# A change to a kernel

A Trainium2 kernel in raw Bass. Each change is traced through the code before it is run; then its result is given, and at the end why.

## The inputs

The reference program's inputs, by name, type and shape:

~~~text
x: float32 [8, 96, 64, 64]
L0_conv_in_proj_w: float32 [384, 96]
L0_conv_conv_w: float32 [192, 1, 4]
L0_conv_conv_b: float32 [192]
L0_conv_x_proj_w: float32 [38, 192]
L0_conv_dt_proj_w: float32 [192, 6]
L0_conv_dt_proj_b: float32 [192]
L0_conv_A_log: float32 [192, 16]
L0_conv_D: float32 [192]
L0_conv_out_proj_w: float32 [96, 192]
L0_conv_ln_gamma: float32 [96]
L0_conv_ln_beta: float32 [96]
L1_attn_Wqkv: float32 [96, 288]
L1_attn_bqkv: float32 [288]
L1_attn_Wff: float32 [96, 96]
L1_attn_bff: float32 [96]
L1_ffn_W1: float32 [384, 96]
L1_ffn_b1: float32 [384]
L1_ffn_W2: float32 [96, 384]
L1_ffn_b2: float32 [96]
~~~

## The kernel

This version passes the check below. Parts that the changes do not touch are left out, as marked.

~~~python
import numpy as np
import concourse.bass as bass
from concourse import mybir
from contextlib import ExitStack
B, C, L = 8, 96, 4096
INNER, STATE, TAPS, RANK = 192, 16, 4, 6
HEADS, HIDDEN = 6, 384
T = 512
CH = L // T
HALO = TAPS - 1
QUADS = C // 32
HALVES = INNER // C
SUB = 8
KS = 32 // SUB
BLOCKS = INNER // SUB
TRIPLES = BLOCKS // QUADS
HBLK = BLOCKS // HALVES
NHC = 6
CLAMP = 20.0
LEAD = 2
def block_of(j):
    half, i = divmod(j, HBLK)
    return half, i % QUADS, i // QUADS
def build(nc, I, out):
    f32, f32r, f16 = mybir.dt.float32, mybir.dt.float32r, mybir.dt.float16
    fp8 = mybir.dt.float8e5
    ALU = mybir.AluOpType
    ACT = mybir.ActivationFunctionType
    AX = mybir.AxisListType
    ctx = ExitStack()
    with ctx:
        def sb(name, shape, dt=f32):
            return ctx.enter_context(nc.sbuf_tensor(name, shape, dt))
        def bank(name):
            return ctx.enter_context(nc.psum_tensor(name, [128, T], f32))
        def sem(name):
            return ctx.enter_context(nc.semaphore(name))
        class Progress:
            def __init__(self, name, per=1):
                self.sem, self.per = sem(name), per
            def at(self, k, n=None):
                return k * self.per + (LEAD * self.per + (self.per if n is None else n))
        h = sb("h", [128, BLOCKS, T])
        gx = [h[0:C, 0:CH, :], h[0:C, CH:2 * CH, :]]
        stage = h[:, 2 * CH:BLOCKS, :].rearrange("p k t -> p (k t)")
        cwb = stage[0:C, 0:768].rearrange("p (t c) -> p t c", c=INNER)
        wxm = stage[0:C, 768:768 + INNER]
# ... lines 48 to 51 left out
        wz = sb("wz", [C, INNER])
        wcv = sb("wcv", [C, TAPS, INNER])
        cb = sb("cb", [C, HALVES])
        dsk = sb("dsk", [C, HALVES])
# ... lines 56 to 61 left out
        selK = sb("selK", [128, KS, 128], f32r)
        sumsel = sb("sumsel", [128, KS, 32])
        A = sb("A", [128, BLOCKS])
# ... lines 65 to 92 left out
        cgs = sb("cgs", [C, 2])
        un = sb("un", [C, HALO + T])
        raw = sb("raw", [C, 4, T])
        xz = sb("xz", [C, 2, 4, T])
        st = sb("st", [128, T], f32r)
        Bb = sb("Bb", [128, 2, T])
        Cb = sb("Cb", [128, 2, T])
        xb = sb("xb", [C, HALVES, T])
        sp = sb("sp", [C, HALVES, T])
        dl, du = xb, sp
        rr = sb("rr", [C, 4, HALVES, T], f32r)
        sk = sb("sk", [128, 2, HALVES * QUADS, T], f32r)
        dbu = sb("dbu", [128, 2, T])
        hc = sb("hc", [128, NHC, T])
        yv = sb("yv", [C, HALVES, T])
        xq = sb("xq", [C, T])
        sq = sb("sq", [C, T])
        rs = sb("rs", [C, T])
        tq = sb("tq", [C, T])
        tT = sb("tT", [128, T // 128, C + 1])
        G = sb("G", [C + 1, C + 1])
        ga = sb("ga", [C + 1, C])
        gk = sb("gk", [C, C])
        gp = sb("gp", [C, C])
        MT = sb("MT", [C + 1, C])
        x1 = sb("x1", [C, T])
        x1s = nc.dram_tensor("x1s", (C, L), f32).ap()
# ... lines 120 to 126 left out
        Y, P, QA, QB = bank("Y"), bank("P"), bank("QA"), bank("QB")
        DA = [bank("DA0"), bank("DA1")]
        DU = [bank("DU0"), bank("DU1")]
# ... lines 130 to 138 left out
        x_in, xq_in = sem("x_in"), sem("xq_in")
        sk_in = [sem("sk_in0"), sem("sk_in1")]
        o_out, x1_out, x1_in = sem("o_out"), sem("x1_out"), sem("x1_in")
        normed = Progress("normed")
        gset = Progress("gset")
        front_mm = Progress("front_mm", 4)
        front_ev = Progress("front_ev", 4)
        silued = Progress("silued")
        back_mm = Progress("back_mm", 5)
        back_ev = Progress("back_ev", 5)
        rest_st = Progress("rest_st")
# ... lines 150 to 154 left out
        da_bc, du_bc = Progress("da_bc", BLOCKS), Progress("du_bc", BLOCKS)
        exp_done = Progress("exp_done", BLOCKS)
        tt_done = Progress("tt_done", BLOCKS)
        scanned = Progress("scanned", BLOCKS)
# ... lines 159 to 169 left out
        f_ln, f_rs, f_q8 = (Progress(n) for n in ("f_ln", "f_rs", "f_q8"))
        f_up, f_h16, f_hb, f_h8 = Progress("f_up", 3), Progress("f_h16", 3), Progress("f_hb", 3), Progress("f_h8")
# ... lines 172 to 178 left out
        def credit(eng, sems):
            for s in sems:
                eng.sem_inc(s.sem, LEAD * s.per)
        block = ctx.enter_context(nc.Block())
        def own_wait(eng):
            eng.sem_inc(passed, 1)
        EXP_LN = "natural_log_exp_and_others"
        STACK_IN = 16 * 4 * QUADS
        def batches(eng, batch):
            with eng.Fori(0, B - 1) as b:
                batch(b, True)
            batch(B - 1, False)
# ... lines 191 to 207 left out
        WEIGHTS_IN = 16 * len(weights)
        @block.sync
        def _(sp_eng):
# ... lines 211 to 217 left out
            def load_front(b, c, k):
                sp_eng.wait_ge(front_mm.sem, front_mm.at(k - 1))
                lo = 0 if c == 0 else HALO
                sp_eng.dma_start(un[:, HALO - lo:HALO + T],
                                 I["x"][b, :, c * T - lo:(c + 1) * T]).then_inc(x_in, 16)
            def load_post(b, c, k):
                sp_eng.wait_ge(post_dve.sem, post_dve.at(k - 1, 2))
                sp_eng.dma_start(xq[:, :], I["x"][b, :, c * T:(c + 1) * T]).then_inc(xq_in, 16)
            def keep_x1(k, c):
                sp_eng.wait_ge(post_dve.sem, post_dve.at(k, 2))
                sp_eng.dma_start(x1s[:, c * T:(c + 1) * T], x1[:, :]).then_inc(x1_out, 16)
            def stack(k, p):
                sp_eng.wait_ge(da_bc.sem, da_bc.at(k - 2))
                sp_eng.wait_ge(du_bc.sem, du_bc.at(k - 2))
                sp_eng.wait_ge(rest_done.sem, rest_done.at(k))
                sp_eng.wait_ge(round_done.sem, round_done.at(k))
                for v in range(4):
                    for q in range(QUADS):
                        sp_eng.dma_start(
                            sk[32 * v:32 * v + 32, p, q:HALVES * QUADS:QUADS, :].bitcast(f32),
                            rr[32 * q:32 * q + 32, v, :, :].bitcast(f32)).then_inc(sk_in[p], 16)
            load_front(0, 0, 0)
            load_front(0, 1, 1)
            stack(0, 0)
            def batch(b, more):
                for c in range(CH):
                    g = b * CH + c
                    if c + 2 < CH or more:
                        load_front(b + (c + 2) // CH, (c + 2) % CH, g + 2)
                    if c > 0:
                        load_post(b, c - 1, g - 1)
                        keep_x1(g - 1, c - 1)
                    if c + 1 < CH or more:
                        stack(g + 1, (c + 1) % 2)
                load_post(b, CH - 1, b * CH + CH - 1)
                keep_x1(b * CH + CH - 1, CH - 1)
                sp_eng.wait_ge(x1_out, b * (16 * CH) + 16 * (CH + 1))
                sp_eng.wait_ge(hc_done.sem, hc_done.at(b * CH + CH - 1))
                sp_eng.dma_start(x2, x1s.rearrange("c (k t) -> c k t", t=T)).then_inc(x1_in, 16)
                for c in range(CH):
                    k = b * CH + c
                    sp_eng.wait_ge(f_out.sem, f_out.at(k))
                    sp_eng.dma_start(out[b, :, c * T:(c + 1) * T], yo[:, :]).then_inc(o_out, 16)
# ... lines 261 to 263 left out
        def _(pool):
# ... lines 265 to 268 left out
            def clamp(k):
                pool.wait_ge(back_ev.sem, back_ev.at(k, 3))
                pool.wait_ge(rest_done.sem, rest_done.at(k - 1))
                pool.wait_ge(round_done.sem, round_done.at(k - 1))
                own_wait(nc.gpsimd)
                nc.gpsimd.tensor_scalar(sp[:, :, :], xb[:, :, :], CLAMP, None, ALU.min).then_inc(clamped.sem, 1)
            def product(g, j, p):
                pool.wait_ge(scanned.sem, scanned.at(g, j + 1))
                if j == 0:
                    pool.wait_ge(back_ev.sem, back_ev.at(g, 5))
                if j % QUADS == 0:
                    pool.wait_ge(summed.sem, summed.at(g, j // QUADS - NHC // QUADS + 1))
                nc.gpsimd.tensor_tensor(hc[:, j % NHC, :], h[:, j, :], Cb[:, p, :], ALU.mult)\
                    .then_inc(hc_done.sem, 1)
            clamp(0)
            def batch(b, more):
                for c in range(CH):
                    g = b * CH + c
                    for j in range(BLOCKS):
                        product(g, j, c % 2)
                        if j == 13 and (c + 1 < CH or more):
                            clamp(g + 1)
            batches(pool, batch)
        @block.scalar
        def _(act):
            credit(nc.scalar, by_act)
            act.wait_ge(w_in, WEIGHTS_IN)
            nc.scalar.preload_act_table_set(EXP_LN)
            nc.scalar.activation(A[:, :], A[:, :], ACT.Exp).then_inc(w_act, 1)
            act.wait_ge(w_act, 1)
            nc.scalar.mul(A[:, :], A[:, :], -1.0).then_inc(w_act, 1)
            act.wait_ge(g_dist, 1)
            nc.scalar.activation(gt[:, 0, :], QA[0:C, 0:B], ACT.Square).then_inc(g_sq, 1)
# ... lines 302 to 309 left out
            def set_batch(b):
                nc.scalar.copy(cgs[:, 0:1], gsc[:, bass.ds(b, 1)])
                nc.scalar.copy(cgs[:, 1:2], gsh[:, bass.ds(b, 1)]).then_inc(gset.sem, 1)
                act.wait_ge(gset.sem, gset.at(b))
            def norm(k, c, count):
                act.wait_ge(x_in, 16 * (count + 1))
                lo = HALO if c == 0 else 0
                if lo:
                    act.wait_ge(front_mm.sem, front_mm.at(k - 1))
                    nc.scalar.copy(un[:, 0:HALO], zero[0:C, 0:HALO])
                nc.scalar.activation(un[:, lo:], un[:, lo:], ACT.Identity, bias=cgs[:, 1:2],
                                     scale=cgs[:, 0:1]).then_inc(normed.sem, 1)
            def front_evac(k, n):
                act.wait_ge(front_mm.sem, front_mm.at(k, n + 1))
                if n == 0:
                    act.wait_ge(silued.sem, silued.at(k - 1))
                if n < 2:
                    nc.scalar.copy(raw[:, 2 + n, :], P[0:C, :]).then_inc(front_ev.sem, 1)
                else:
                    nc.scalar.activation(raw[:, n - 2, :], P[0:C, :], ACT.Identity,
                                         bias=cb[:, n - 2:n - 1]).then_inc(front_ev.sem, 1)
            def silu(k, p):
                act.wait_ge(front_ev.sem, front_ev.at(k))
                act.wait_ge(gated.sem, gated.at(k - 2))
                nc.scalar.activation(xz[:, p, :, :], raw[:, :, :], ACT.Silu).then_inc(silued.sem, 1)
                nc.scalar.preload_act_table_set(EXP_LN)
            def round_bcd(k):
                act.wait_ge(back_mm.sem, back_mm.at(k, 1))
                act.wait_ge(back_mm.sem, back_mm.at(k - 1))
                nc.scalar.copy(st[:, :], P[:, :]).then_inc(back_ev.sem, 1)
            def dt_evac(k, half):
                act.wait_ge(back_mm.sem, back_mm.at(k, 2 + half))
                act.wait_ge(rest_done.sem, rest_done.at(k - 1))
                nc.scalar.activation(xb[:, half, :], P[0:C, :], ACT.Identity,
                                     bias=dtb[:, half:half + 1]).then_inc(back_ev.sem, 1)
            def bc_evac(k, n, p):
                act.wait_ge(back_mm.sem, back_mm.at(k, 4 + n))
                if n == 0:
                    act.wait_ge(tt_done.sem, tt_done.at(k - 2))
                else:
                    act.wait_ge(hc_done.sem, hc_done.at(k - 2))
                nc.scalar.copy((Bb, Cb)[n][:, p, :], P[:, :]).then_inc(back_ev.sem, 1)
            def softplus(k):
                act.wait_ge(clamped.sem, clamped.at(k))
                nc.scalar.activation(sp[:, :, :], sp[:, :, :], ACT.Exp).then_inc(sp_exp.sem, 1)
                act.wait_ge(sp_exp.sem, sp_exp.at(k))
                nc.scalar.activation(sp[:, :, :], sp[:, :, :], ACT.Ln, bias=1.0).then_inc(sp_ln.sem, 1)
            def round_parts(k):
                act.wait_ge(delta_done.sem, delta_done.at(k))
                nc.scalar.copy(rr[:, 0, :, :], dl[:, :, :]).then_inc(round_done.sem, 1)
                act.wait_ge(du_done.sem, du_done.at(k))
                nc.scalar.copy(rr[:, 2, :, :], du[:, :, :]).then_inc(round_done.sem, 1)
            def exp_block(g, j):
                act.wait_ge(da_bc.sem, da_bc.at(g, j + 1))
                nc.scalar.activation(DA[j % 2][:, :], DA[j % 2][:, :], ACT.Exp,
                                     scale=A[:, j:j + 1]).then_inc(exp_done.sem, 1)
            def inv_std(k, n):
                act.wait_ge(post_mm.sem, post_mm.at(k, 2 + 2 * n))
                act.wait_ge(post_dve.sem, post_dve.at(k, 1) if n else post_dve.at(k - 1, 3))
                nc.scalar.activation(rs[:, :], QB[0:C, :], ACT.Ln, bias=epsn[0:C, :]).then_inc(post_ln.sem, 1)
                act.wait_ge(post_ln.sem, post_ln.at(k, n + 1))
                nc.scalar.activation(rs[:, :], rs[:, :], ACT.Exp, scale=-0.5).then_inc(post_act.sem, 1)
            def square(k, n):
                act.wait_ge(post_mm.sem, post_mm.at(k, 1 + 2 * n))
                act.wait_ge(post_mm.sem, post_mm.at(k, 2) if n else post_mm.at(k - 1, 4))
                nc.scalar.activation(sq[:, :], QA[0:C, :], ACT.Square).then_inc(post_act.sem, 1)
            def affine(k):
                act.wait_ge(post_dve.sem, post_dve.at(k, 1))
                nc.scalar.activation(tq[:, :], tq[:, :], ACT.Identity, bias=bet[:, :],
                                     scale=gam[:, :]).then_inc(post_act.sem, 1)
            def token_copy(k):
                act.wait_ge(post_mm.sem, post_mm.at(k, 5))
                act.wait_ge(post_mm.sem, post_mm.at(k - 1, 6))
                nc.scalar.copy(tT[:, :, 0:C], QB[:, 0:4 * C].rearrange("p (a c) -> p a c", c=C))\
                    .then_inc(post_act.sem, 1)
            set_batch(0)
            norm(0, 0, 0)
            for n in range(4):
                front_evac(0, n)
            silu(0, 0)
            norm(1, 1, 1)
            round_bcd(0)
            dt_evac(0, 0)
            dt_evac(0, 1)
            bc_evac(0, 0, 0)
            bc_evac(0, 1, 0)
            softplus(0)
            round_parts(0)
            for n in range(4):
                front_evac(1, n)
            def batch(b, more):
                for c in range(CH):
                    g = b * CH + c
                    back, front, post = c + 1 < CH or more, c + 2 < CH or more, c > 0
                    p = (c + 1) % 2
                    for j in range(BLOCKS):
                        exp_block(g, j)
                        if back:
                            if j == 6:
                                silu(g + 1, p)
                            if j == 9:
                                round_bcd(g + 1)
                            if j in (12, 13):
                                dt_evac(g + 1, j - 12)
                            if j in (14, 15):
                                bc_evac(g + 1, j - 14, p)
                            if j == 16:
                                softplus(g + 1)
                            if j == 19:
                                act.wait_ge(sk_in[c % 2], (b * (CH // 2) + (c // 2 + 1)) * STACK_IN)
                                round_parts(g + 1)
                        if front:
                            if j == 7:
                                if c + 2 == CH:
                                    set_batch(b + 1)
                                norm(g + 2, (c + 2) % CH, g + 2)
                            if j in (9, 10):
                                front_evac(g + 2, j - 9)
                            if j == 20:
                                front_evac(g + 2, 2)
                            if j == 23:
                                front_evac(g + 2, 3)
                        if post:
                            if j == 8:
                                square(g - 1, 0)
                            if j == 11:
                                inv_std(g - 1, 0)
                            if j == 14:
                                affine(g - 1)
                            if j == 17:
                                square(g - 1, 1)
# ... lines 441 to 451 left out
                for s in range(CH + 4):
                    if 0 <= s - 1 < CH:
                        k = b * CH + s - 1
                        act.wait_ge(f_cen.sem, f_cen.at(k))
                        act.wait_ge(f_var.sem, f_var.at(k - 1))
                        nc.scalar.activation(sq[:, :], DA[(s - 1) % 2][0:C, :], ACT.Square).then_inc(f_sq.sem, 1)
                    if 0 <= s - 2 < CH:
                        k = b * CH + s - 2
                        act.wait_ge(f_var.sem, f_var.at(k))
                        act.wait_ge(f_q8.sem, f_q8.at(k - 1))
                        nc.scalar.activation(rs[:, :], DU[0][0:C, :], ACT.Ln, bias=epsn[0:C, :]).then_inc(f_ln.sem, 1)
                        act.wait_ge(f_ln.sem, f_ln.at(k))
                        nc.scalar.activation(rs[:, :], rs[:, :], ACT.Exp, scale=-0.5).then_inc(f_rs.sem, 1)
                    if 0 <= s - 3 < CH:
                        k = b * CH + s - 3
                        for m, bk in enumerate((DU[1], QA, QB)):
                            act.wait_ge(f_up.sem, f_up.at(k, m + 1))
                            if m == 0:
                                act.wait_ge(f_h8.sem, f_h8.at(k - 1))
                            nc.scalar.copy(h16[:, m, :], bk[:, :]).then_inc(f_h16.sem, 1)
                    if 0 <= s - 4 < CH:
                        k = b * CH + s - 4
# ... lines 474 to 478 left out
        def _(dve):
            steps = [0]
            def step(ins):
                steps[0] += 1
                ins.then_inc(w_dve, 1)
                dve.wait_ge(w_dve, steps[0])
# ... lines 485 to 508 left out
            step(nc.vector.tensor_copy(selC[:, :], cst[:, 128:256]))
            step(nc.vector.tensor_copy(selK[:, :, :], cst[:, 256:768].rearrange("p (k m) -> p k m", m=128)))
            step(nc.vector.tensor_scalar(w1q[:, :], w1f, 1.0, None, ALU.mult, saturate=False))
            step(nc.vector.tensor_scalar(w2q[:, :, :], w2f, 1.0, None, ALU.mult, saturate=False))
            step(nc.vector.tensor_scalar(b1h[:, :], b1f[:, :], 1.0, None, ALU.mult, saturate=False))
            step(nc.vector.tensor_scalar(b2h[:, :], b2f[:, :], 1.0, None, ALU.mult, saturate=False))
            step(nc.vector.tensor_copy(b1q[:, :], b1h[:, :]))
            nc.vector.tensor_copy(b2q[:, :], b2h[:, :]).then_inc(w_ready, 1)
# ... lines 517 to 519 left out
            nc.vector.scalar_tensor_tensor(out=gsh[:, :], in0=QA[0:C, B:2 * B], scalar=-1.0, in1=gsc[:, :],
                                           op0=ALU.mult, op1=ALU.mult).then_inc(g_shift, 1)
            def rest_bcd(k):
                dve.wait_ge(back_ev.sem, back_ev.at(k, 1))
                for q in (32, 96):
                    last = nc.vector.tensor_tensor(st[q:q + 32, :], P[q:q + 32, :], st[q:q + 32, :], ALU.subtract)
                last.then_inc(rest_st.sem, 1)
            def delta(k, p):
                dve.wait_ge(sp_ln.sem, sp_ln.at(k))
                dve.wait_ge(rest_done.sem, rest_done.at(k - 1))
                dve.wait_ge(round_done.sem, round_done.at(k - 1))
                nc.vector.tensor_tensor(dl[:, :, :], xb[:, :, :], sp[:, :, :], ALU.max).then_inc(delta_done.sem, 1)
                dve.wait_ge(delta_done.sem, delta_done.at(k))
                dve.wait_ge(silued.sem, silued.at(k))
                nc.vector.tensor_tensor(du[:, :, :], dl[:, :, :], xz[:, p, 0:2, :], ALU.mult).then_inc(du_done.sem, 1)
            def rest(k, n):
                dve.wait_ge(round_done.sem, round_done.at(k, n + 1))
                dve.wait_ge(du_done.sem, du_done.at(k))
                src = (dl, du)[n]
                nc.vector.tensor_tensor(rr[:, 2 * n + 1, :, :], src[:, :, :], rr[:, 2 * n, :, :], ALU.subtract)\
                    .then_inc(rest_done.sem, 1)
            def input_term(g, j, p):
                dve.wait_ge(du_bc.sem, du_bc.at(g, j + 1))
                if j == 0:
                    dve.wait_ge(back_ev.sem, back_ev.at(g, 4))
                nc.vector.tensor_tensor(dbu[:, j % 2, :], DU[j % 2][:, :], Bb[:, p, :], ALU.mult)\
                    .then_inc(tt_done.sem, 1)
            def scan(g, j):
                dve.wait_ge(exp_done.sem, exp_done.at(g, j + 1))
                dve.wait_ge(tt_done.sem, tt_done.at(g, j + 1))
                dve.wait_ge(hc_done.sem, hc_done.at(g - 1, j + 1))
                dve.wait_ge(scanned.sem, scanned.at(g - 1, j + 1))
                nc.vector.tensor_tensor_scan(h[:, j, :], DA[j % 2][:, :], dbu[:, j % 2, :], h[:, j, T - 1:T],
                                             ALU.mult, ALU.add).then_inc(scanned.sem, 1)
            def skip(k, half, p):
                dve.wait_ge(summed.sem, summed.at(k, TRIPLES // 2 * (half + 1)))
                if half == 0:
                    dve.wait_ge(post_mm.sem, post_mm.at(k - 1, 1))
                nc.vector.scalar_tensor_tensor(out=yv[:, half, :], in0=xz[:, p, half, :], scalar=dsk[:, half:half + 1],
                                               in1=Y[0:C, :], op0=ALU.mult, op1=ALU.add).then_inc(y_ev.sem, 1)
            def gate(k, p):
                dve.wait_ge(y_ev.sem, y_ev.at(k))
                nc.vector.tensor_tensor(yv[:, :, :], yv[:, :, :], xz[:, p, 2:4, :], ALU.mult).then_inc(gated.sem, 1)
            def scale_out(k):
                dve.wait_ge(post_act.sem, post_act.at(k, 2))
                dve.wait_ge(post_dve.sem, post_dve.at(k - 1, 2))
                nc.vector.tensor_tensor(tq[:, :], QA[0:C, :], rs[:, :], ALU.mult).then_inc(post_dve.sem, 1)
            def add_x(k, c):
                dve.wait_ge(post_act.sem, post_act.at(k, 3))
                dve.wait_ge(xq_in, (k + 1) * 16)
                dve.wait_ge(x1_out, (k + 1) * 16)
                dve.wait_ge(post_mm.sem, post_mm.at(k - 1, 3))
                nc.vector.tensor_tensor(x1[:, :], tq[:, :], xq[:, :], ALU.add).then_inc(post_dve.sem, 1)
            def token_norm(k, c):
                dve.wait_ge(post_act.sem, post_act.at(k, 5))
                nc.vector.tensor_tensor(th[0:C, c, :], QA[0:C, :], rs[:, :], ALU.mult).then_inc(post_dve.sem, 1)
            def gram(k, c):
                dve.wait_ge(post_mm.sem, post_mm.at(k, 6))
                dve.wait_ge(post_dve.sem, post_dve.at(k - 1))
                if c == 0:
                    nc.vector.tensor_copy(G[:, :], QB[0:C + 1, 0:C + 1]).then_inc(post_dve.sem, 1)
                else:
                    nc.vector.tensor_tensor(G[:, :], QB[0:C + 1, 0:C + 1], G[:, :], ALU.add)\
                        .then_inc(post_dve.sem, 1)
            rest_bcd(0)
            delta(0, 0)
            rest(0, 0)
            rest(0, 1)
            def batch(b, more):
                dve.wait_ge(f_out.sem, f_out.at(b * CH - 1))
                dve.wait_ge(hc_done.sem, hc_done.at(b * CH - 1))
                nc.vector.memset(h[:, :, T - 1], 0.0).then_inc(h_zero.sem, 1)
                dve.wait_ge(h_zero.sem, h_zero.at(b))
                for c in range(CH):
                    g = b * CH + c
                    back, post = c + 1 < CH or more, c > 0
                    for j in range(BLOCKS):
                        input_term(g, j, c % 2)
                        if j:
                            scan(g, j - 1)
                        if post:
                            if j == 4:
                                skip(g - 1, 1, (c - 1) % 2)
                                gate(g - 1, (c - 1) % 2)
                            if j == 11:
                                scale_out(g - 1)
                            if j == 14:
                                add_x(g - 1, c - 1)
                            if j == 20:
                                token_norm(g - 1, c - 1)
                            if j == 23:
                                gram(g - 1, c - 1)
                        if back:
                            if j == 9:
                                rest_bcd(g + 1)
                            if j == 17:
                                delta(g + 1, (c + 1) % 2)
                            if j == 20:
                                rest(g + 1, 0)
                            if j == 21:
                                rest(g + 1, 1)
                        if j == 18:
                            skip(g, 0, c % 2)
                    scan(g, BLOCKS - 1)
                k, c = b * CH + CH - 1, CH - 1
                skip(k, 1, c % 2)
                gate(k, c % 2)
                scale_out(k)
                add_x(k, c)
                token_norm(k, c)
                gram(k, c)
                dve.wait_ge(fold_mm.sem, fold_mm.at(b, 1))
                nc.vector.tensor_copy(ga[:, :], QA[0:C + 1, 0:C]).then_inc(fold_ev.sem, 1)
                dve.wait_ge(fold_mm.sem, fold_mm.at(b, 2))
                nc.vector.tensor_tensor(gk[:, :], QB[0:C, 0:C], mask[:, :], ALU.mult).then_inc(fold_ev.sem, 1)
                dve.wait_ge(fold_mm.sem, fold_mm.at(b, 3))
                nc.vector.tensor_copy(gp[:, :], QA[0:C, 0:C]).then_inc(fold_ev.sem, 1)
# ... lines 637 to 639 left out
                for s in range(CH + 5):
# ... lines 641 to 646 left out
                    if 0 <= s - 2 < CH:
                        k = b * CH + s - 2
                        dve.wait_ge(f_rs.sem, f_rs.at(k))
                        dve.wait_ge(f_up.sem, f_up.at(k - 1))
                        own_wait(nc.vector)
                        nc.vector.tensor_tensor(q8[:, :], DA[(s - 2) % 2][0:C, :], rs[:, :], ALU.mult,
                                                saturate=False).then_inc(f_q8.sem, 1)
                    if 0 <= s - 3 < CH:
                        k = b * CH + s - 3
                        for m in range(3):
                            dve.wait_ge(f_h16.sem, f_h16.at(k, m + 1))
                            nc.vector.tensor_scalar(h16[:, m, :], h16[:, m, :], b1q[:, m:m + 1], None, ALU.add)\
                                .then_inc(f_hb.sem, 1)
                        dve.wait_ge(f_hb.sem, f_hb.at(k))
                        dve.wait_ge(f_down.sem, f_down.at(k - 1))
                        own_wait(nc.vector)
                        nc.vector.tensor_scalar(h8[:, :, :], h16[:, :, :], 0.0, None, ALU.max, saturate=False)\
                            .then_inc(f_h8.sem, 1)
                    if 0 <= s - 4 < CH:
# ... lines 666 to 673 left out
        def _(pe):
            mm = nc.tensor.matmul
            credit(nc.tensor, by_pe)
            def one(o, left, right):
                return mm(o, left, right, start=True, stop=True)
            pe.wait_ge(g_mean, 1)
            pe.wait_ge(w_in, WEIGHTS_IN)
            one(QA[0:C, 0:B], grp[:, 1, :], gt[:, 3, :])
            one(QA[0:C, B:2 * B], grp[:, 0, :], gt[:, 3, :]).then_inc(g_dist, 1)
            pe.wait_ge(g_sum, 1)
            one(QB[0:C, 0:B], grp[:, 0, :], gt[:, 1, :]).then_inc(g_var, 1)
            pe.wait_ge(w_ready, 1)
            pe.wait_ge(g_shift, 1)
            def z_proj(k, n):
                if n == 0:
                    pe.wait_ge(normed.sem, normed.at(k))
                    pe.wait_ge(rest_st.sem, rest_st.at(k - 1))
                else:
                    pe.wait_ge(front_ev.sem, front_ev.at(k, 1))
                one(P[0:C, :], wz[:, n * C:(n + 1) * C], un[:, HALO:]).then_inc(front_mm.sem, 1)
            def conv(k, v, t):
                if t == 0:
                    if v == 0:
                        pe.wait_ge(front_ev.sem, front_ev.at(k, 2))
                        pe.wait_ge(back_ev.sem, back_ev.at(k - 1))
                    else:
                        pe.wait_ge(front_ev.sem, front_ev.at(k, 3))
                last = mm(P[0:C, :], wcv[:, t, v * C:(v + 1) * C], un[:, t:t + T], start=(t == 0), stop=(t == TAPS - 1))
                if t == TAPS - 1:
                    last.then_inc(front_mm.sem, 1)
            def x_proj(k, c, p):
                pe.wait_ge(silued.sem, silued.at(k))
                if c == 1:
                    pe.wait_ge(f_y16.sem, f_y16.at(k - 2))
                for v in range(HALVES):
                    last = mm(P[:, :], wx[:, v, :], xz[:, p, v, :], start=(v == 0), stop=(v == HALVES - 1))
                last.then_inc(back_mm.sem, 1)
            def dt_proj(k, v, z_between):
                if v == 0:
                    pe.wait_ge(rest_st.sem, rest_st.at(k))
                    if z_between:
                        pe.wait_ge(front_ev.sem, front_ev.at(k + 1, 2))
                else:
                    pe.wait_ge(back_ev.sem, back_ev.at(k, 2))
                mm(P[0:C, :], dtw1[:, v * C:(v + 1) * C], st[:, :], start=True, stop=False)
                mm(P[0:C, :], dtw2[:, v * C:(v + 1) * C], st[:, :], start=False, stop=True).then_inc(back_mm.sem, 1)
            def spread_bc(k, n):
                pe.wait_ge(back_ev.sem, back_ev.at(k, 3 + n))
                one(P[:, :], (selB, selC)[n][:, :], st[:, :]).then_inc(back_mm.sem, 1)
            def spread_block(g, j, p, c):
                half, q, kk = block_of(j)
                if j == 0:
                    pe.wait_ge(sk_in[p], sk_value(g, c))
                    if c == 0:
                        pe.wait_ge(f_q8.sem, f_q8.at(g - 1))
                        pe.wait_ge(f_h16.sem, f_h16.at(g - 1))
                pe.wait_ge(scanned.sem, scanned.at(g, j - 1))
                one(DA[j % 2][:, :], selK[0:64, kk, :], sk[0:64, p, half * QUADS + q, :]).then_inc(da_bc.sem, 1)
                pe.wait_ge(tt_done.sem, tt_done.at(g, j - 1))
                one(DU[j % 2][:, :], selK[64:128, kk, :], sk[64:128, p, half * QUADS + q, :]).then_inc(du_bc.sem, 1)
            def sk_value(g, c):
                return (g - c) * (STACK_IN // 2) + (c // 2 + 1) * STACK_IN
            def sum_states(g, t, c):
                kk = t % KS
                pe.wait_ge(hc_done.sem, hc_done.at(g, QUADS * (t + 1)))
                if t == 0:
                    pe.wait_ge(y_ev.sem, y_ev.at(g - 1))
                    if c == 0:
                        pe.wait_ge(f_x2.sem, f_x2.at(g - 1))
                if t == KS:
                    pe.wait_ge(y_ev.sem, y_ev.at(g, 1))
                for q in range(QUADS):
                    last = mm(Y[32 * q:32 * q + 32, :], sumsel[:, kk, :], hc[:, (QUADS * t + q) % NHC, :],
                              start=(kk == 0), stop=(kk == KS - 1))
                last.then_inc(summed.sem, 1)
            def out_proj(k, c):
                pe.wait_ge(gated.sem, gated.at(k))
                pe.wait_ge(post_dve.sem, post_dve.at(k - 1, 3))
                if c == 0:
                    pe.wait_ge(f_h16.sem, f_h16.at(k - 1))
                for v in range(HALVES):
                    last = mm(QA[0:C, :], wo[:, v, :], yv[:, v, :], start=(v == 0), stop=(v == HALVES - 1))
                last.then_inc(post_mm.sem, 1)
            def variance(k, n):
                pe.wait_ge(post_act.sem, post_act.at(k, 4 if n else 1))
                if n == 0:
                    pe.wait_ge(post_dve.sem, post_dve.at(k - 1))
                one(QB[0:C, :], avg[:, :], sq[:, :]).then_inc(post_mm.sem, 1)
            def centre(k, c):
                pe.wait_ge(post_dve.sem, post_dve.at(k, 2))
                one(QA[0:C, :], cen[:, :], x1[:, :]).then_inc(post_mm.sem, 1)
            def to_tokens(k, c):
                pe.wait_ge(post_dve.sem, post_dve.at(k, 3))
                for a in range(T // 128):
                    last = nc.tensor.transpose(QB[:, a * C:(a + 1) * C], th[0:C, c, a * 128:(a + 1) * 128],
                                               ident[:, :])
                last.then_inc(post_mm.sem, 1)
            def gram(k):
                pe.wait_ge(post_act.sem, post_act.at(k, 6))
                for a in range(T // 128):
                    last = mm(QB[0:C + 1, 0:C + 1], tT[:, a, :], tT[:, a, :], start=(a == 0), stop=(a == T // 128 - 1))
                last.then_inc(post_mm.sem, 1)
            def front_all(k):
                z_proj(k, 0)
                z_proj(k, 1)
                for v in range(HALVES):
                    for t in range(TAPS):
                        conv(k, v, t)
            front_all(0)
            x_proj(0, 0, 0)
            dt_proj(0, 0, False)
            dt_proj(0, 1, False)
            spread_bc(0, 0)
            spread_bc(0, 1)
            pe.wait_ge(back_ev.sem, back_ev.at(0))
            front_all(1)
            def batch(b, more):
                for c in range(CH):
                    g = b * CH + c
                    back, front, post = c + 1 < CH or more, c + 2 < CH or more, c > 0
                    for j in range(BLOCKS):
                        spread_block(g, j, c % 2, c)
                        if post and j in (0, 3):
                            sum_states(g - 1, 6 + j // 3, c - 1)
                        if j >= 6 and j % 3 == 0:
                            sum_states(g, j // 3 - 2, c)
                        if post:
                            if j == 7:
                                out_proj(g - 1, c - 1)
                            if j == 10:
                                variance(g - 1, 0)
                            if j == 16:
                                centre(g - 1, c - 1)
                            if j == 18:
                                variance(g - 1, 1)
                            if j == 22:
                                to_tokens(g - 1, c - 1)
                            if j == 23:
                                gram(g - 1)
                        if back:
                            if j == 8:
                                x_proj(g + 1, c + 1, (c + 1) % 2)
                            if j in (12, 13):
                                dt_proj(g + 1, j - 12, front)
                            if j in (14, 15):
                                spread_bc(g + 1, j - 14)
                        if front:
                            if j in (9, 10):
                                z_proj(g + 2, j - 9)
                            if j >= 16:
                                conv(g + 2, (j - 16) // TAPS, (j - 16) % TAPS)
                c = CH - 1
                k = b * CH + c
                sum_states(k, 6, c)
                sum_states(k, 7, c)
                out_proj(k, c)
                variance(k, 0)
                centre(k, c)
                variance(k, 1)
                to_tokens(k, c)
                gram(k)
                pe.wait_ge(post_dve.sem, post_dve.at(k))
                one(QA[0:C + 1, 0:C], G[:, :], wkv[:, 0:C]).then_inc(fold_mm.sem, 1)
                pe.wait_ge(fold_ev.sem, fold_ev.at(b, 1))
                one(QB[0:C, 0:C], wkv[:, C:2 * C], ga[:, :]).then_inc(fold_mm.sem, 1)
                pe.wait_ge(fold_ev.sem, fold_ev.at(b, 2))
                one(QA[0:C, 0:C], gk[:, :], wff[:, :]).then_inc(fold_mm.sem, 1)
                pe.wait_ge(fold_ev.sem, fold_ev.at(b, 3))
                one(QB[0:C + 1, 0:C], wqT[:, :], gp[:, :]).then_inc(fold_mm.sem, 1)
                pe.wait_ge(fold_ev.sem, fold_ev.at(b, 4))
                pe.wait_ge(scanned.sem, scanned.at(k))
                pe.wait_ge(tt_done.sem, tt_done.at(k))
                pe.wait_ge(y_ev.sem, y_ev.at(k))
                if more:
                    pe.wait_ge(front_ev.sem, front_ev.at(k + 2))
                for s in range(CH + 4):
                    if s < CH:
                        k = b * CH + s
                        pe.wait_ge(f_x2.sem, f_x2.at(k - 1))
                        one(Y[0:C, :], MT[:, :], th[:, s, :]).then_inc(f_apply.sem, 1)
                    if 0 <= s - 1 < CH:
                        k = b * CH + s - 1
                        pe.wait_ge(f_x2.sem, f_x2.at(k))
                        pe.wait_ge(f_q8.sem, f_q8.at(k - 2))
                        one(DA[(s - 1) % 2][0:C, :], cen[:, :], x2[:, s - 1, :]).then_inc(f_cen.sem, 1)
                    if 0 <= s - 2 < CH:
                        k = b * CH + s - 2
                        pe.wait_ge(f_sq.sem, f_sq.at(k))
                        pe.wait_ge(f_ln.sem, f_ln.at(k - 1))
                        one(DU[0][0:C, :], avg[:, :], sq[:, :]).then_inc(f_var.sem, 1)
                    if 0 <= s - 3 < CH:
                        k = b * CH + s - 3
                        pe.wait_ge(f_q8.sem, f_q8.at(k))
                        for m, bk in enumerate((DU[1], QA, QB)):
                            pe.wait_ge(f_h16.sem, f_h16.at(k - 1, m + 1))
                            own_wait(nc.tensor)
                            one(bk[:, :], w1q[:, 128 * m:128 * m + 128], q8[:, :]).then_inc(f_up.sem, 1)
                    if 0 <= s - 4 < CH:
                        k = b * CH + s - 4
# ... lines 873 to 879 left out
def kernel(x, L0_conv_in_proj_w, L0_conv_conv_w, L0_conv_conv_b, L0_conv_x_proj_w, L0_conv_dt_proj_w,
# ... lines 881 to 901 left out
    def cols(v, m):
        return np.asarray(v).reshape(m, -1).T
# ... lines 904 to 926 left out
    for name, a in laid.items():
        arrays[f"in_{name}"] = np.ascontiguousarray(a)
        aps[name] = nc.dram_tensor(f"in_{name}", a.shape, mybir.dt.from_np(a.dtype), kind="ExternalInput").ap()
    out = nc.dram_tensor("out_0", (B, C, L), mybir.dt.float32, kind="ExternalOutput").ap()
# ... lines 931 to 934 left out
~~~

## The check

Each version is built for the chip and then run in the instruction-level simulator with its race detector on. The run must end, and the outputs must be finite and agree with the reference within bounds. A version can fail by a data race, a semaphore race, a deadlock, NaN or inf, wrong values, a read of memory that it has not written, or a refusal by the build. The simulator fills memory that was never written with NaN and refuses most reads of bytes that still belong to an earlier tile.

## Change 1, to the kernel above

~~~diff
--- before.py
+++ after.py
@@ -15,6 +15,7 @@
 BLOCKS = INNER // SUB
 TRIPLES = BLOCKS // QUADS
 HBLK = BLOCKS // HALVES
+NDBU = 3
 NHC = 6
 CLAMP = 20.0
 LEAD = 2
@@ -102,7 +103,7 @@
         dl, du = xb, sp
         rr = sb("rr", [C, 4, HALVES, T], f32r)
         sk = sb("sk", [128, 2, HALVES * QUADS, T], f32r)
-        dbu = sb("dbu", [128, 2, T])
+        dbu = sb("dbu", [128, NDBU, T])
         hc = sb("hc", [128, NHC, T])
         yv = sb("yv", [C, HALVES, T])
         xq = sb("xq", [C, T])
@@ -286,7 +287,7 @@
                     g = b * CH + c
                     for j in range(BLOCKS):
                         product(g, j, c % 2)
-                        if j == 13 and (c + 1 < CH or more):
+                        if j == 10 and (c + 1 < CH or more):
                             clamp(g + 1)
             batches(pool, batch)
         @block.scalar
@@ -405,27 +406,27 @@
                     for j in range(BLOCKS):
                         exp_block(g, j)
                         if back:
-                            if j == 6:
+                            if j == 5:
                                 silu(g + 1, p)
-                            if j == 9:
+                            if j == 7:
                                 round_bcd(g + 1)
-                            if j in (12, 13):
-                                dt_evac(g + 1, j - 12)
-                            if j in (14, 15):
-                                bc_evac(g + 1, j - 14, p)
+                            if j in (10, 11):
+                                dt_evac(g + 1, j - 10)
+                            if j in (13, 14):
+                                bc_evac(g + 1, j - 13, p)
+                            if j == 12:
+                                softplus(g + 1)
                             if j == 16:
-                                softplus(g + 1)
-                            if j == 19:
                                 act.wait_ge(sk_in[c % 2], (b * (CH // 2) + (c // 2 + 1)) * STACK_IN)
                                 round_parts(g + 1)
                         if front:
-                            if j == 7:
+                            if j == 6:
                                 if c + 2 == CH:
                                     set_batch(b + 1)
                                 norm(g + 2, (c + 2) % CH, g + 2)
-                            if j in (9, 10):
-                                front_evac(g + 2, j - 9)
-                            if j == 20:
+                            if j in (11, 12):
+                                front_evac(g + 2, j - 11)
+                            if j == 19:
                                 front_evac(g + 2, 2)
                             if j == 23:
                                 front_evac(g + 2, 3)
@@ -539,17 +540,18 @@
                 nc.vector.tensor_tensor(rr[:, 2 * n + 1, :, :], src[:, :, :], rr[:, 2 * n, :, :], ALU.subtract)\
                     .then_inc(rest_done.sem, 1)
             def input_term(g, j, p):
+                dve.wait_ge(scanned.sem, scanned.at(g, j + 1 - NDBU))
                 dve.wait_ge(du_bc.sem, du_bc.at(g, j + 1))
                 if j == 0:
                     dve.wait_ge(back_ev.sem, back_ev.at(g, 4))
-                nc.vector.tensor_tensor(dbu[:, j % 2, :], DU[j % 2][:, :], Bb[:, p, :], ALU.mult)\
+                nc.vector.tensor_tensor(dbu[:, j % NDBU, :], DU[j % 2][:, :], Bb[:, p, :], ALU.mult)\
                     .then_inc(tt_done.sem, 1)
             def scan(g, j):
                 dve.wait_ge(exp_done.sem, exp_done.at(g, j + 1))
                 dve.wait_ge(tt_done.sem, tt_done.at(g, j + 1))
                 dve.wait_ge(hc_done.sem, hc_done.at(g - 1, j + 1))
                 dve.wait_ge(scanned.sem, scanned.at(g - 1, j + 1))
-                nc.vector.tensor_tensor_scan(h[:, j, :], DA[j % 2][:, :], dbu[:, j % 2, :], h[:, j, T - 1:T],
+                nc.vector.tensor_tensor_scan(h[:, j, :], DA[j % 2][:, :], dbu[:, j % NDBU, :], h[:, j, T - 1:T],
                                              ALU.mult, ALU.add).then_inc(scanned.sem, 1)
             def skip(k, half, p):
                 dve.wait_ge(summed.sem, summed.at(k, TRIPLES // 2 * (half + 1)))
@@ -593,12 +595,16 @@
                 for c in range(CH):
                     g = b * CH + c
                     back, post = c + 1 < CH or more, c > 0
+                    if c == 0:
+                        input_term(g, 0, 0)
                     for j in range(BLOCKS):
-                        input_term(g, j, c % 2)
-                        if j:
-                            scan(g, j - 1)
+                        if j + 1 < BLOCKS:
+                            input_term(g, j + 1, c % 2)
+                        elif c + 1 < CH:
+                            input_term(g + 1, 0, (c + 1) % 2)
+                        scan(g, j)
                         if post:
-                            if j == 4:
+                            if j == 3:
                                 skip(g - 1, 1, (c - 1) % 2)
                                 gate(g - 1, (c - 1) % 2)
                             if j == 11:
@@ -610,17 +616,16 @@
                             if j == 23:
                                 gram(g - 1, c - 1)
                         if back:
-                            if j == 9:
+                            if j == 7:
                                 rest_bcd(g + 1)
+                            if j == 14:
+                                delta(g + 1, (c + 1) % 2)
+                            if j == 16:
+                                rest(g + 1, 0)
                             if j == 17:
-                                delta(g + 1, (c + 1) % 2)
-                            if j == 20:
-                                rest(g + 1, 0)
-                            if j == 21:
                                 rest(g + 1, 1)
                         if j == 18:
                             skip(g, 0, c % 2)
-                    scan(g, BLOCKS - 1)
                 k, c = b * CH + CH - 1, CH - 1
                 skip(k, 1, c % 2)
                 gate(k, c % 2)
@@ -687,7 +692,7 @@
             def z_proj(k, n):
                 if n == 0:
                     pe.wait_ge(normed.sem, normed.at(k))
-                    pe.wait_ge(rest_st.sem, rest_st.at(k - 1))
+                    pe.wait_ge(back_ev.sem, back_ev.at(k - 1, 3))
                 else:
                     pe.wait_ge(front_ev.sem, front_ev.at(k, 1))
                 one(P[0:C, :], wz[:, n * C:(n + 1) * C], un[:, HALO:]).then_inc(front_mm.sem, 1)
@@ -708,29 +713,37 @@
                 for v in range(HALVES):
                     last = mm(P[:, :], wx[:, v, :], xz[:, p, v, :], start=(v == 0), stop=(v == HALVES - 1))
                 last.then_inc(back_mm.sem, 1)
-            def dt_proj(k, v, z_between):
+            def dt_proj(k, v):
                 if v == 0:
                     pe.wait_ge(rest_st.sem, rest_st.at(k))
-                    if z_between:
-                        pe.wait_ge(front_ev.sem, front_ev.at(k + 1, 2))
                 else:
                     pe.wait_ge(back_ev.sem, back_ev.at(k, 2))
                 mm(P[0:C, :], dtw1[:, v * C:(v + 1) * C], st[:, :], start=True, stop=False)
                 mm(P[0:C, :], dtw2[:, v * C:(v + 1) * C], st[:, :], start=False, stop=True).then_inc(back_mm.sem, 1)
-            def spread_bc(k, n):
+            def spread_bc(k, n, z_before):
+                if n == 0 and z_before:
+                    pe.wait_ge(front_ev.sem, front_ev.at(k + 1, 2))
                 pe.wait_ge(back_ev.sem, back_ev.at(k, 3 + n))
                 one(P[:, :], (selB, selC)[n][:, :], st[:, :]).then_inc(back_mm.sem, 1)
-            def spread_block(g, j, p, c):
+            def spread_du(g, j, c):
                 half, q, kk = block_of(j)
                 if j == 0:
-                    pe.wait_ge(sk_in[p], sk_value(g, c))
+                    pe.wait_ge(sk_in[c % 2], sk_value(g, c))
+                    if c == 0:
+                        pe.wait_ge(f_rs.sem, f_rs.at(g - 1))
+                        pe.wait_ge(f_h16.sem, f_h16.at(g - 1))
+                pe.wait_ge(tt_done.sem, tt_done.at(g, j - 1))
+                one(DU[j % 2][:, :], selK[64:128, kk, :], sk[64:128, c % 2, half * QUADS + q, :])\
+                    .then_inc(du_bc.sem, 1)
+            def spread_delta(g, j, c):
+                half, q, kk = block_of(j)
+                if j == 0:
+                    pe.wait_ge(sk_in[c % 2], sk_value(g, c))
                     if c == 0:
                         pe.wait_ge(f_q8.sem, f_q8.at(g - 1))
-                        pe.wait_ge(f_h16.sem, f_h16.at(g - 1))
                 pe.wait_ge(scanned.sem, scanned.at(g, j - 1))
-                one(DA[j % 2][:, :], selK[0:64, kk, :], sk[0:64, p, half * QUADS + q, :]).then_inc(da_bc.sem, 1)
-                pe.wait_ge(tt_done.sem, tt_done.at(g, j - 1))
-                one(DU[j % 2][:, :], selK[64:128, kk, :], sk[64:128, p, half * QUADS + q, :]).then_inc(du_bc.sem, 1)
+                one(DA[j % 2][:, :], selK[0:64, kk, :], sk[0:64, c % 2, half * QUADS + q, :])\
+                    .then_inc(da_bc.sem, 1)
             def sk_value(g, c):
                 return (g - c) * (STACK_IN // 2) + (c // 2 + 1) * STACK_IN
             def sum_states(g, t, c):
@@ -781,18 +794,24 @@
                         conv(k, v, t)
             front_all(0)
             x_proj(0, 0, 0)
-            dt_proj(0, 0, False)
-            dt_proj(0, 1, False)
-            spread_bc(0, 0)
-            spread_bc(0, 1)
+            dt_proj(0, 0)
+            dt_proj(0, 1)
+            spread_bc(0, 0, False)
+            spread_bc(0, 1, False)
             pe.wait_ge(back_ev.sem, back_ev.at(0))
             front_all(1)
             def batch(b, more):
                 for c in range(CH):
                     g = b * CH + c
                     back, front, post = c + 1 < CH or more, c + 2 < CH or more, c > 0
+                    if c == 0:
+                        spread_du(g, 0, 0)
                     for j in range(BLOCKS):
-                        spread_block(g, j, c % 2, c)
+                        if j + 1 < BLOCKS:
+                            spread_du(g, j + 1, c)
+                        spread_delta(g, j, c)
+                        if j + 1 == BLOCKS and c + 1 < CH:
+                            spread_du(g + 1, 0, c + 1)
                         if post and j in (0, 3):
                             sum_states(g - 1, 6 + j // 3, c - 1)
                         if j >= 6 and j % 3 == 0:
@@ -811,17 +830,17 @@
                             if j == 23:
                                 gram(g - 1)
                         if back:
-                            if j == 8:
+                            if j == 6:
                                 x_proj(g + 1, c + 1, (c + 1) % 2)
-                            if j in (12, 13):
-                                dt_proj(g + 1, j - 12, front)
-                            if j in (14, 15):
-                                spread_bc(g + 1, j - 14)
+                            if j in (9, 10):
+                                dt_proj(g + 1, j - 9)
+                            if j in (13, 14):
+                                spread_bc(g + 1, j - 13, front)
                         if front:
-                            if j in (9, 10):
-                                z_proj(g + 2, j - 9)
-                            if j >= 16:
-                                conv(g + 2, (j - 16) // TAPS, (j - 16) % TAPS)
+                            if j in (11, 12):
+                                z_proj(g + 2, j - 11)
+                            if j >= 15 and j < 23:
+                                conv(g + 2, (j - 15) // TAPS, (j - 15) % TAPS)
                 c = CH - 1
                 k = b * CH + c
                 sum_states(k, 6, c)
~~~

### Trace

1. Hunks, in order.
- `NDBU = 3` is new; `dbu` grows from 2 to 3 slots of 2048 bytes per partition.
- Pool: `clamp(g + 1)` moves from j 13 to j 10.
- ACT: silu goes to 5, round_bcd to 7, dt_evac to 10/11, softplus to 12, bc_evac to 13/14, round_parts to 16, norm to 6, front_evac to 11/12/19/23.
- `input_term` gains a `scanned` wait and `dbu` is indexed by `j % NDBU` there and in `scan`.
- DVE: trip j now issues term j+1 and then scan j, crossing into g+1; gate goes to j 3, rest_bcd to 7, delta to 14, rest to 16/17.
- PE: `z_proj` waits `back_ev` 3 rather than `rest_st`; the front_ev wait moves from `dt_proj` to `spread_bc`.
- PE: `spread_block` splits into `spread_du` (DU banks) and `spread_delta` (DA banks), with a new `f_rs` wait.
- PE: x_proj goes to 6, dt_proj to 9/10, spread_bc to 13/14, z_proj to 11/12, conv to 15..22.

2. `dbu` slots. Term j writes slot j%3, last read by scan j-3. The wait is `scanned.at(g, j + 1 - NDBU)`, that is j-2 scans, 0..j-3. For j=23 it is 21 scans, 0..20, and slot 2 was scan 20's. For (g+1,0), 24%3=0, the slot belonged to scan 21 of g; `at(g+1,-2)` is 22 scans of g. For g=0, j=0 the value is 48-2=46, below the LEAD amount of 48 that `scanned.at` carries everywhere. Closed. Scan j reads slot j%3 after `tt_done.at(g, j + 1)`.

3. DU banks. `spread_du(g,j)` waits `tt_done.at(g, j - 1)`: terms 0..j-2, and DU[j%2] was last read by term j-2. For (g+1,0) the count is through term 22 of g, the last reader of DU[0]. For (g+1,1) it is through term 23, the reader of DU[1]. The two engines are thus never in one bank unordered.

4. DA banks. `spread_delta(g,j)` waits `scanned.at(g, j - 1)`: scans 0..j-2. Scan j-2 itself waited for exp j-2, so both users of DA[j%2] are done. Closed.

5. Batch start. Does `spread_du(g,0)` with `f_rs.at(g - 1)` protect DU[0] after the feed-forward part? DU[0] is read by the Ln, which signals `f_ln`, waited before the Exp that signals `f_rs`. DU[1] is read by the h16 copy, covered by `f_h16.at(g - 1)`. DA is read by square and by the q8 product; `f_q8` stays in `spread_delta` before DA[0], and DA[1] follows on the same queue. Can the PE hang on `f_rs` at g=0? The value is 2; DVE's old wait `f_rs.at(k)` already counts those 2, so the crediting exists (its list is left out). Closed.

6. `sk`. `spread_du(g + 1, 0, c + 1)` waits `sk_in[(c+1)%2]` at `sk_value(g+1, c+1)`, where g-c is unchanged. Stack(g+2) overwrites that half only after both `da_bc.at(g)` and `du_bc.at(g)`; the early du of g+1 reads the other half, whose next writer, stack(g+3), waits for `at(g+1)`. Closed.

7. `Bb`. Term (g+1,0) waits `back_ev.at(g+1, 4)`; ACT's increments stay in the order round, dt, dt, B, C even with softplus between, so 4 means B is in place. `bc_evac(g+1,0)` waits `tt_done.at(g-1)`, the last readers of that half.

8. Bank P, the riskiest reorder. The new sequence is x_proj(6), dt 0(9), dt 1(10), z 0(11), z 1(12), B(13), C(14), conv(15..22).
- x_proj: `silued.at(g+1)` follows all four front_ev of g+1.
- dt 0: `rest_st` follows DVE's read and ACT's copy. dt 1: `back_ev` 2.
- z 0: `back_ev.at(k - 1, 3)`, both dt results read. z 1: `front_ev` 1.
- B: `front_ev.at(k + 1, 2)`, both z results read. C: `back_ev` 4.
- conv v=0: `back_ev.at(k - 1)`, all five. conv v=1: `front_ev` 3.
With front false, B waits only `back_ev` 3, and no z lies between. Prologue: `front_all(1)` comes after `back_ev.at(0)`. At c==0 x_proj is still the first P write of the batch and keeps the `f_y16` wait. Every handover has its wait.

9. `st`, `xb`, `sp`. round_bcd waits `back_mm.at(k - 1)`, so spread_bc has read the old st. dt_evac waits `rest_done.at(k - 1)`; clamp adds `round_done`. delta overwrites xb only after `sp_ln`, which follows the clamp's read. The waits are keyed to counts, so the move changes nothing.

10. Hang, j 0..8. DVE at j=3 waits `summed` 8 of g-1: PE at j=3 issues du(4), delta(3), then sum 7. Term 4 and scan 3 precede the skip and need exactly those two. Sum 7 needs product 23 of g-1, whose scan is complete. ACT j=5 silu needs that gate; PE j=6 x_proj needs silu after delta(5). ACT j=7 round_bcd needs x_proj; DVE j=7 follows. Norm at j=6 needs `x_in` from load_front(g+2), which waits `front_mm.at(g+1)`, finished in the preceding trip.

11. Hang, j 9..17. PE j=10 dt 1 needs ACT's dt_evac at 10, which needs dt 0, issued at j=9, and delta(10), issued earlier at j=10. ACT j=11: dt_evac 1, then front_evac 0, which needs z 0 at PE j=11, which needs dt_evac 1: in order. ACT j=12 softplus needs the clamp, after product 10. Product 9 needs sum 1 at PE j=9, with hc_done 6; product 10 needs scan 10, and clamp needs dt_evac 1. None needs ACT past 12. PE j=13 B needs front_evac 1 at ACT 12. DVE j=14 add_x needs affine at ACT 14, after C at PE 14, before which du(15) and delta(14) need only term 13 and scan 12. delta(g+1) needs softplus at 12. ACT 16 waits for stack(g), already consumed, then delta. DVE 16 and 17 rest.

12. Hang, j 18..23. PE sum 4 at 18 waits `y_ev.at(g,1)` from DVE's skip at 18, which waits sum 3 at PE 15; du(19) and delta(18) precede the sum. conv at 19 needs front_evac 2 at ACT 19, after delta(19). PE at 23 blocks in du(g+1,0) until stack(g+1): that needs rest (DVE 17) and keep_x1(g-1) (add_x, DVE 14), not gram. Delta(23) is already issued. DVE at 23 then takes term (g+1,0), scan 23, gram. ACT lines 441 to 451 are left out; DVE is now one scan further ahead at each j, which only loosens waits there. At c=7 neither side advances to g+1; c=0 of the next batch issues du and term 0 on both sides, keeping 24 per chunk.

13. `rr` and `xz`. round_parts waits stack g's full count before rewriting rr; rest follows through `round_done`. silu(g+1) waits `gated.at(g-1)`, which covers skip and gate of that half, while du(g-1) and x_proj(g-1) came long before. `raw` is rewritten only after `silued.at(k - 1)`.

14. Legality and space. The same operands are used: DU in PSUM with Bb in SBUF for DVE, one PSUM tensor input, which the Trainium skill's PSUM page allows. The scan likewise reads one tensor from PSUM. Space grows by 2048 bytes per partition; the total cannot be formed because allocations are left out.

15. Forecast: no unordered access and no cycle was found. The riskiest access is z_proj entering P between the dt and B evacuations, closed by `front_ev.at(k + 1, 2)` in `spread_bc` and `back_ev.at(k - 1, 3)` in `z_proj`. The version should pass; the residual doubt is the unseen SBUF total.

Verdict before the run: it passes the check (chance of passing: 86 in 100).

### Result

The version passed the check.

## Why change 1 passed

A near version failed with a data race:

~~~text
RaceCondition: Single-core race (core 0)
WRITE(dbu) without proper synchronization with prior op READ(dbu) which is DVE instruction #107, but this WRITE is only synchronized with DVE instructions through #105.
Prior Instruction I-10741 : DVE TensorScalarPtr wait:S[scanned]>=R[DVE_tmp_10738] out=[dt.float32@h_set:[[12288, 128], [1, 512]]] in=[dt.float32@DA0_set:[[512, 128], [1, 512]], dt.float32@h_set+511:[[12288, 128], [1, 1]], dt.float32@dbu_set:[[1024, 128], [1, 512]]] op0=AluOpType.mult reverse0=False op1=AluOpType.add reverse1=False apply_transpose=False is_tensor_scalar_addr=False is_scalar_tensor_tensor=True is_tensor_tensor_scan=True negate_second_output=False  update:S[scanned]++1
[cut]
~~~

From that version to this one:

~~~diff
--- before.py
+++ after.py
@@ -16,4 +16,5 @@
 TRIPLES = BLOCKS // QUADS
 HBLK = BLOCKS // HALVES
+NDBU = 3
 NHC = 6
 CLAMP = 20.0
@@ -103,5 +104,5 @@
         rr = sb("rr", [C, 4, HALVES, T], f32r)
         sk = sb("sk", [128, 2, HALVES * QUADS, T], f32r)
-        dbu = sb("dbu", [128, 2, T])
+        dbu = sb("dbu", [128, NDBU, T])
         hc = sb("hc", [128, NHC, T])
         yv = sb("yv", [C, HALVES, T])
@@ -540,8 +541,9 @@
                     .then_inc(rest_done.sem, 1)
             def input_term(g, j, p):
+                dve.wait_ge(scanned.sem, scanned.at(g, j + 1 - NDBU))
                 dve.wait_ge(du_bc.sem, du_bc.at(g, j + 1))
                 if j == 0:
                     dve.wait_ge(back_ev.sem, back_ev.at(g, 4))
-                nc.vector.tensor_tensor(dbu[:, j % 2, :], DU[j % 2][:, :], Bb[:, p, :], ALU.mult)\
+                nc.vector.tensor_tensor(dbu[:, j % NDBU, :], DU[j % 2][:, :], Bb[:, p, :], ALU.mult)\
                     .then_inc(tt_done.sem, 1)
             def scan(g, j):
@@ -550,5 +552,5 @@
                 dve.wait_ge(hc_done.sem, hc_done.at(g - 1, j + 1))
                 dve.wait_ge(scanned.sem, scanned.at(g - 1, j + 1))
-                nc.vector.tensor_tensor_scan(h[:, j, :], DA[j % 2][:, :], dbu[:, j % 2, :], h[:, j, T - 1:T],
+                nc.vector.tensor_tensor_scan(h[:, j, :], DA[j % 2][:, :], dbu[:, j % NDBU, :], h[:, j, T - 1:T],
                                              ALU.mult, ALU.add).then_inc(scanned.sem, 1)
             def skip(k, half, p):
~~~

The easiest place to break was `dbu`. The rule, from the message, is that a DVE write must be synchronized with the prior read, even when that read is DVE's own.

In the old kernel, PE gave that order. The old `spread_block` took `scanned.at(g, j - 1)` before both matmuls, so `du_bc.at(g, j + 1)` implied scans 0..j-2, the last readers of slot j%2. The new `spread_du` waits only `tt_done.at(g, j - 1)`, so `du_bc` no longer carries that order.

The near version has two slots and no `scanned` wait in `input_term`. Its message shows DVE instruction #107 reading `dbu_set` at offset 0 and `DA0_set`, and writing `h_set` at offset 0, which is scan 0. The unsynchronized writer is likely term 2, which reuses slot 0. It is ordered only through #105, likely term 0, which is what `tt_done.at(g, 1)` gives.

Here `dve.wait_ge(scanned.sem, scanned.at(g, j + 1 - NDBU))` makes term j wait for scans 0..j-3. Slot j%3 was last read by scan j-3. The third slot lets term j go without waiting for scan j-2. Three slots with no such wait (not run) would still be short: PE's earlier `spread_delta(g, j-2)` implies only scans 0..j-4.

On a chip. No chip run of this version is shown, and a pass in the simulator leaves that open.

The trace in hindsight. The forecast was right. Step 2 decided it: j=23 waits for 21 scans, slot 2 was scan 20's, and term (g+1,0) waits for 22 scans of g, with scan 21 the last reader of slot 0. All three recount correctly. One remark was false, without harm: step 12 says that DVE being one scan further ahead "only loosens waits" in the ACT lines left out. DVE work kept at index j, such as `token_norm` at 20, now follows term j+1 and scan j instead of term j and scan j-1, so a wait that depends on it is tighter; the pass shows that no cycle came of it. Step 2 did not say that the old order came through `du_bc`, which the near version's failure exposes. The pass settles, for the simulator, the space doubt of steps 14 and 15, the hang traces of steps 10 to 12 and the P handovers of step 8. Step 5 rested on the left-out credit lists, and step 12 on ACT lines left out. Step 14 left the space total open.

To carry over. When one matmul's wait is split so that a consumer's semaphore no longer implies an older read, recount each reused slot of that consumer and check that a wait, direct or through another engine, or an explicit drain covers its last reader, even on the same engine.
